# A change to a kernel

A Trainium2 kernel in Tile for eight cores. Each change is traced through the code before it is run; then its result is given, and at the end why.

## The inputs

From the reference program:

~~~python
kernel_name = 'mk_flamingo_gated_d1_seqx_r4_6e78ff'
~~~

The reference program's inputs, by name, type and shape, before any split over the cores:

~~~text
x: bfloat16 [16, 256, 512]
ctx_512: bfloat16 [16, 256, 128]
g_xattn: bfloat16 [1]
g_ffn: bfloat16 [1]
L0_xattn_Wq: bfloat16 [512, 512]
L0_xattn_Wkv_expand: bfloat16 [1024, 128]
L0_xattn_Wout: bfloat16 [512, 512]
L0_ffn_w_gate_up: bfloat16 [2816, 512]
L0_ffn_w_down: bfloat16 [512, 1408]
~~~

## The kernel

This version passes the check below. Lines that stand in the diff are not repeated here, as marked.

~~~python
import concourse.bass as bass
from concourse import mybir
from concourse.libnrt import (
    PhysicalAddress,
    get_dma_mask_from_physical,
    logical_to_physical_core_id,
)
F32 = mybir.dt.float32
BF16 = mybir.dt.bfloat16
F16 = mybir.dt.float16
ACTF = mybir.ActivationFunctionType
ALU = mybir.AluOpType
AX = mybir.AxisListType
P = 128
NT = 4
D = 512
L = 128
NH = 16
HD = 32
NI = 1408
NIT = NI // P
CH = NI // 4
MAGIC = 1536.0
QMAX = 127.0
QEPS = 1e-8
LNEPS = 1e-5
S1F = 4 * CH
# ... lines 28 to 33 stand in the diff
        "x": (r, None, None),
        "ctx_512": (r, None, None),
        "L0_ffn_w_gate_up": (r, None),
        "L0_ffn_w_down": (r, None),
    }
def kernel(tc, ins, outs):
    nc = tc.nc
    x, ctx = ins["x"], ins["ctx_512"]
    wq, wkv, wout = ins["L0_xattn_Wq"], ins["L0_xattn_Wkv_expand"], ins["L0_xattn_Wout"]
    w1, w2 = ins["L0_ffn_w_gate_up"], ins["L0_ffn_w_down"]
# ... lines 44 to 49 stand in the diff
        tc.tile_pool(name="small", bufs=4) as small,
        tc.tile_pool(name="mm", bufs=4, space=bass.MemoryType.PSUM) as mmp,
        tc.tile_pool(name="pair", bufs=2, space=bass.MemoryType.PSUM) as prp,
    ):
        x_sb = [const.tile([P, D], BF16, name=f"x_sb{t}") for t in range(NT)]
# ... lines 55 to 96 stand in the diff
                G.affine_select(
# ... lines 98 to 408 stand in the diff
                    first = arm.logical - rank
                    par = arm.node_id_4 & 1
                    dst = logical_to_physical_core_id(first, par, trn_type="TRN2")
                    pa = PhysicalAddress.from_phys(dst)
                    masks = [
                        get_dma_mask_from_physical(
                            logical_to_physical_core_id(first + r, par, trn_type="TRN2"), dst
                        )
                        for r in range(8)
                    ]
                    if rank == 0:
                        cc.wait_inc(
                            cc.sems[2 + i], sum(m.bit_count() for m in masks[1:]), acquire=[yrecv[i][:, 1:8, :]]
                        )
                        nc.sync.dma_start(out=outv[t][:, :, s0 * 64 : (s0 + n) * 64], in_=yrecv[i][:])
                    else:
                        cc.remote_dma(
                            yrecv[i][:, rank, :], yrecv[i][:, 0, :], remote_sem=cc.sems[2 + i],
                            pid=pa.pnc, routing_id=pa.rid, dma_engine_mask=masks[rank],
                        )
# ... lines 429 to 525 stand in the diff
~~~

## The check

Each version is built for the chip and then run in the instruction-level simulator with its race detector on. The run must end, and the outputs must be finite and agree with the reference within bounds. A version can fail by a data race, a semaphore race, a deadlock, NaN or inf, wrong values, a read of memory that it has not written, or a refusal by the build. The simulator fills memory that was never written with NaN and refuses most reads of bytes that still belong to an earlier tile. Tile gives a tile its slot at its first write; tiles of one tag take their slots in the order in which the code first writes them, while other ready work may be reordered; a deadlock over slots is found when the kernel is built.

## Change 1, to the kernel above

~~~diff
--- before.py
+++ after.py
@@ -28,6 +28,28 @@
 S2F = NIT * 64
 VW = HD + 1
 SCALE = 1.0 / float(HD) ** 0.5
+ORDER = """
+w1abs:V trctx:P ctxT_:A trwkv0:P trwkv1:P wkvT_0:A st_0:V wkvT_1:A kp00:P w1sc:V kp01:P rs0:G kT_00:A vp0:P w1a3:V
+trwq1:P w1a0:V w1a1:G kT_01:A w1a2:V trwq0:P xn_0:V vv_0:A wqT_1:V kp10:P xtr0:P wqT_0:V kT_10:A trwo0:P tanh:A
+xnT_0:V kp11:P w1b3:V trwo1:P woT_0:V kT_11:A w1d_3:G qp0:P st_2:V woT_1:A st_3:V vp2:P rs2:G qT_0:A vp3:P vp1:P
+vv_2:A xn_2:V sc000:P rs3:G w1b2:V vv_1:A w1b0:V sc001:P w1d_2:V ex000:A w1d_0:V xtr2:P xn_3:V w1b1:V ex001:A xtr3:P
+xnT_2:V w1d_1:G mk00:V qp2:P vv_3:A xnT_3:V mk01:V av00:P qT_2:A w2abs:V qp3:P sc201:P qT_3:A nm00:V av01:P ex201:A
+w2sc:V sc300:P st_1:V w1t1:P w1t0:P ex300:A mk21:G sc200:P w2a:V w1t3:P nm01:V slot1_0:A sc310:P rs1:G ex200:A
+slot1_3:V slot1_1:V atr0:P w2b:V av21:P ex310:A aT_0:V w1t2:P sc301:P mk20:V pj0:P slot1_2:A mk30:G w2d_:V ex301:A
+nm21:V w2t:P xn_1:V bca:G av20:P x2_0:V slot2_:A xtr1:P sc311:P nm20:V xnT_1:A bcb:G av30:P xm0:V xc_0:V ex311:A
+am0:V qp1:P sq0:A mk31:V atr2:P ve0:V nm30:V qT_1:A rr0:G av31:P aT_2:V ed0:V sc111:P mi0:V nm31:V sc110:P xa0:G
+ex111:A sx0:V pj2:P xq_0:V ex110:A mk11:V atr3:P xqt0:P x2_2:V aT_3:A sc101:P mk10:V xqT_0:A sc100:P ex101:A xm2:V
+pj3:P xc_2:V am2:V sq2:A av11:P x2_3:V ex100:A gu03:P ve2:V xm3:V nm11:V rr2:G xc_3:V ed2:V am3:V sq3:A av10:P mi2:V
+si03:A gu01:P ve3:V sx2:V xa2:G nm10:V rr3:G xq_2:V ed3:V atr1:P hm03:V si01:A xqt2:P aT_1:V xqT_2:A gu02:P hm01:V
+ha03:V ha01:V gu22:P mi3:V si02:A sx3:V xa3:G hm02:V xq_3:V pj1:P ha02:V si22:A hm22:V gu21:P x2_1:V ha22:V xm1:V
+gu20:P xc_1:V si21:A am1:V sq1:A hm21:V xqt3:P ve1:V ha21:V si20:A gu00:P rr1:G xqT_3:V ed1:V hm20:V mi1:V gu33:P
+ha20:V si00:A xa1:G sx1:V hm00:V xq_1:V gu23:P ha00:V si33:A hi0:V hm33:V xqt1:P hx0:V si23:A gu30:P co0:V xqT_1:V
+hq0:V hm23:V ht00:P si30:A ha33:V ht01:P hT00:V gu12:P hT01:A hm30:V ha23:V ha30:V dn0:P si12:A hi2:V hm12:V hx2:V
+ha12:V co2:V hq2:V gu13:P y0:V sd0:G ht21:P si13:A gu10:P hT21:V hm13:V ha13:V ht20:P si10:A gu11:P hT20:V hm10:V
+ha10:V dn2:P si11:A hm11:V ha11:V hi1:V hx1:V co1:V gu32:P hq1:V y2:V sd2:G ht10:P si32:A ht11:P hT10:V gu31:P
+hT11:V hm32:V ha32:V dn1:P si31:A hm31:V ha31:V hi3:V hx3:V co3:V hq3:V y1:V ht30:P ht31:P sd1:G hT30:V hT31:V dn4:P
+dn3:P y4:V sd4:G y3:V sd3:G
+"""
 def input_shard_spec():
     r = ("core_a", "core_b", "hbm")
     return {
@@ -44,6 +66,7 @@
     out = outs[0]
     groups = [list(range(8))]
     V, S, G, T = nc.vector, nc.scalar, nc.gpsimd, nc.tensor
+    by = {"V": V, "A": S, "G": G}
     with (
         tc.tile_pool(name="const", bufs=1) as const,
         tc.tile_pool(name="work", bufs=2) as work,
@@ -55,42 +78,98 @@
         ctx_sb = const.tile([P, 2, 2, L], BF16, name="ctx_sb")
         wq_sb = const.tile([P, 4, D], BF16, name="wq_sb")
         wkv_sb = const.tile([P, 2, 4, L], BF16, name="wkv_sb")
-        wout_sb = const.tile([P, 4, D], BF16, name="wout_sb")
+        wo_sb = const.tile([P, 4, D], BF16, name="wo_sb")
         w1_sb = const.tile([88, 4, D], BF16, name="w1_sb")
         w2_sb = const.tile([64, NI], BF16, name="w2_sb")
         gx = const.tile([P, 2], BF16, name="gx")
         tg = const.tile([P, 2], F32, name="tg")
         idb = const.tile([P, P], BF16, name="idb")
         idh = const.tile([P, P], F16, name="idh")
+        tri = const.tile([P, P], BF16, name="tri")
         mhalf = const.tile([P, 1], F32, name="mhalf")
-        tri = const.tile([P, P], BF16, name="tri")
-        warm = const.tile([P, 1], F32, name="warm")
+        junk = const.tile([P, 512], BF16, name="junk")
         slot1 = const.tile([P, S1F], BF16, name="slot1")
         all1 = const.tile([P, 8, S1F], BF16, name="all1")
         slot2 = const.tile([P, S2F], BF16, name="slot2")
         all2 = const.tile([P, 8, S2F], BF16, name="all2")
+        ctxT = const.tile([P, NT * P], BF16, name="ctxT")
+        wkvT = [const.tile([P, 4 * P], BF16, name=f"wkvT{h}") for h in range(2)]
+        wqT = const.tile([P, 4, D], BF16, name="wqT")
+        woT = const.tile([P, 4, D], BF16, name="woT")
+        kT = [const.tile([P, 4, 2 * P], BF16, name=f"kT{b}") for b in range(2)]
+        w1q = const.tile([88, 4, D], F16, name="w1q")
+        w1d = const.tile([88, 4, D], BF16, name="w1d")
+        w2q = const.tile([64, NI], F16, name="w2q")
+        w2d = const.tile([64, NI], BF16, name="w2d")
+        am_w = const.tile([P, 8], F32, name="am_w")
+        sc_w = const.tile([P, 8], F32, name="sc_w")
+        iv_w = const.tile([P, 8], F32, name="iv_w")
         pieces = [(0, 0, 8), (1, 0, 8), (2, 0, 8), (3, 0, 4), (3, 4, 4)]
         yrecv = [const.tile([P, 8, n * 64], BF16, name=f"yrecv{i}") for i, (_, _, n) in enumerate(pieces)]
-        def mm_tile(dt=F32):
-            return mmp.tile([P, 512 if dt == F32 else 1024], dt, name="mm", tag="mm")
-        def pair_tile():
-            return prp.tile([P, 2, 512], F32, name="pair", tag="pair")
+        def per_tile(shape, dt, nm):
+            return [const.tile(shape, dt, name=f"{nm}{t}") for t in range(NT)]
+        vv = per_tile([P, NH, VW], BF16, "vv")
+        xn = per_tile([P, D], BF16, "xn")
+        xnT = per_tile([P, 4, P], BF16, "xnT")
+        qT = per_tile([P, 4, P], BF16, "qT")
+        rz = per_tile([P, NH], F32, "rz")
+        asb = per_tile([P, D], BF16, "asb")
+        aT = per_tile([P, 4, P], BF16, "aT")
+        x2 = per_tile([P, D], F32, "x2")
+        xc = per_tile([P, D], F32, "xc")
+        xq = per_tile([P, D], F16, "xq")
+        xqT = per_tile([P, 4, P], BF16, "xqT")
+        st = per_tile([P, 32], F32, "st")
+        def stat(t, i, n=1):
+            return st[t][:, i : i + n]
+        BN, MV, VE, RS, SM, MEAN, SS, VE2, RS2, ESD, AM, M1, IV, SX, R1, ESX, AMC, AMH, M1H, IVH, SH, CO = (
+            0, 6, 8, 9, 10, 11, 12, 13, 14, 15, 16, 17, 18, 19, 20, 21, 22, 26, 27, 28, 29, 30,
+        )
+        ps = {}
+        def mm_tile(key, dt=F32):
+            ps[key] = mmp.tile([P, 512 if dt == F32 else 1024], dt, name="mm", tag="mm")
+            return ps[key]
+        def pair_tile(key):
+            ps[key] = prp.tile([P, 2, 512], F32, name="pair", tag="pair")
+            return ps[key]
+        def copy(e, o, i):
+            if e == "A":
+                S.copy(o, i)
+            else:
+                by[e].tensor_copy(out=o, in_=i)
+        def mul_add(e, o, i, scale, add):
+            if e == "A":
+                S.activation(o, i, ACTF.Copy, bias=add, scale=scale)
+            else:
+                by[e].tensor_scalar(out=o, in0=i, scalar1=scale, scalar2=add, op0=ALU.mult, op1=ALU.add)
+        def clamp(o):
+            V.tensor_scalar(
+                out=o, in0=o, scalar1=MAGIC - QMAX, scalar2=MAGIC + QMAX, op0=ALU.max, op1=ALU.min,
+            )
+        def transposes(dst, srcs, ident):
+            w = srcs[0].shape[0]
+            for i, s in enumerate(srcs):
+                T.transpose(dst[:, i * w : (i + 1) * w], s, ident)
         xf = x[:, :, :].rearrange("b (t p) f -> (b t) p f", p=P)
+        step = {}
+        def define(f):
+            step[f.__name__] = f
+            return f
         def loads():
             nc.sync.dma_start(out=w1_sb[:], in_=w1[:, :].rearrange("(c p) f -> p c f", p=88))
             nc.scalar.dma_start(out=ctx_sb[:], in_=ctx[:, :, :].rearrange("b (p t) f -> p b t f", t=2))
+            nc.sync.dma_start(out=x_sb[0][:], in_=xf[0])
             nc.scalar.dma_start(out=wkv_sb[:], in_=wkv[:, :].rearrange("(h p c) f -> p h c f", h=2, c=4))
-            nc.sync.dma_start(out=x_sb[0][:], in_=xf[0])
-            nc.scalar.dma_start(out=wq_sb[:], in_=wq[:, :].rearrange("(c p) f -> p c f", p=P))
+            nc.sync.dma_start(out=wq_sb[:], in_=wq[:, :].rearrange("(c p) f -> p c f", p=P))
             nc.sync.dma_start(out=x_sb[1][:], in_=xf[1])
-            nc.sync.dma_start(out=wout_sb[:], in_=wout[:, :].rearrange("(c p) f -> p c f", p=P))
+            nc.sync.dma_start(out=wo_sb[:], in_=wout[:, :].rearrange("(c p) f -> p c f", p=P))
             nc.sync.dma_start(out=gx[:, 0:1], in_=ins["g_xattn"][:].unsqueeze(0).to_broadcast([P, 1]))
             nc.sync.dma_start(out=gx[:, 1:2], in_=ins["g_ffn"][:].unsqueeze(0).to_broadcast([P, 1]))
             nc.sync.dma_start(out=w2_sb[:], in_=w2[:, :])
             nc.sync.dma_start(out=x_sb[2][:], in_=xf[2])
             nc.sync.dma_start(out=x_sb[3][:], in_=xf[3])
-        vv = [const.tile([P, NH, VW], BF16, name=f"vv{t}") for t in range(NT)]
         def consts():
+            G.memset(junk[:], 0.0)
             G.memset(mhalf[:], -0.5)
             for ident in (idb, idh):
                 G.memset(ident[:], 1.0)
@@ -98,311 +177,372 @@
                     out=ident[:], in_=ident[:], pattern=[[-1, P]], compare_op=ALU.is_equal,
                     fill=0.0, base=0, channel_multiplier=1,
                 )
-            S.activation(warm[:], mhalf[:], ACTF.Exp)
+            S.activation(iv_w[:, 7:8], mhalf[:], ACTF.Exp)
+            for t in range(NT):
+                G.memset(vv[t][:, :, HD : HD + 1], 1.0)
             G.memset(tri[:], 1.0)
             G.affine_select(
                 out=tri[:], in_=tri[:], pattern=[[1, P]], compare_op=ALU.is_ge, fill=0.0, base=0,
                 channel_multiplier=-1,
             )
-            for t in range(NT):
-                G.memset(vv[t][:, :, HD : HD + 1], 1.0)
-        def ln_stats(src, nm):
-            st = small.tile([P, 6], F32, name=f"st{nm}", tag="st")
-            mv = small.tile([P, 2], F32, name=f"mv{nm}", tag="mv")
-            ve = small.tile([P, 1], F32, name=f"ve{nm}", tag="ve")
-            rs = small.tile([P, 1], F32, name=f"rs{nm}", tag="rs")
-            V.bn_stats(out=st[:], in_=src)
-            V.bn_aggr(out=mv[:], in_=st[:])
-            V.tensor_scalar(out=ve[:], in0=mv[:, 1:2], scalar1=LNEPS, scalar2=None, op0=ALU.add)
-            G.tensor_tensor(out=rs[:], in0=ve[:], in1=mhalf[:], op=ALU.pow)
-            return mv, rs
-        xnT = [const.tile([P, 4, P], BF16, name=f"xnT{t}") for t in range(NT)]
-        lnv = {}
-        def ln1_stats(t):
-            lnv[t] = ln_stats(x_sb[t][:], "a")
-        def ln1_apply(t, evac):
-            mv, rs = lnv[t]
-            xn = work.tile([P, D], BF16, name="xn")
-            V.tensor_scalar(
-                out=xn[:], in0=x_sb[t][:], scalar1=mv[:, 0:1], scalar2=rs[:],
+        @define
+        def trctx(e):
+            transposes(mm_tile("ctx", BF16), [ctx_sb[:, b, t, :] for b in range(2) for t in range(2)], idb[:])
+        @define
+        def ctxT_(e):
+            copy(
+                e, ctxT[:].rearrange("l (b p t) -> l b t p", b=2, t=2),
+                ps["ctx"][:, 0:512].rearrange("l (b t p) -> l b t p", b=2, t=2),
+            )
+        @define
+        def trwkv(e, h):
+            transposes(mm_tile(("wkv", h), BF16), [wkv_sb[:, h, c, :] for c in range(4)], idb[:])
+        @define
+        def wkvT_(e, h):
+            copy(
+                e, wkvT[h][:].rearrange("l (p c) -> l c p", c=4),
+                ps["wkv", h][:, 0:512].rearrange("l (c p) -> l c p", c=4),
+            )
+        def tr_square(key, src, half):
+            ks = (2 * half, 2 * half + 1)
+            transposes(
+                mm_tile(key, BF16), [src[:, c, k * P : (k + 1) * P] for k in ks for c in range(4)], idb[:],
+            )
+        def square_out(e, key, dst, half):
+            copy(e, dst[:, 2 * half : 2 * half + 2, :].rearrange("p k o -> p (k o)"), ps[key][:])
+        @define
+        def trwq(e, h):
+            tr_square(("wq", h), wq_sb, h)
+        @define
+        def wqT_(e, h):
+            square_out(e, ("wq", h), wqT, h)
+        @define
+        def trwo(e, h):
+            tr_square(("wo", h), wo_sb, h)
+        @define
+        def woT_(e, h):
+            square_out(e, ("wo", h), woT, h)
+        @define
+        def tanh(e):
+            S.activation(tg[:], gx[:], ACTF.Tanh)
+        @define
+        def kp(e, b, h):
+            p = mm_tile(("k", b, h))
+            for mm in range(2):
+                m = 2 * h + mm
+                T.matmul(
+                    p[:, mm * 256 : (mm + 1) * 256], lhsT=wkvT[0][:, m * P : (m + 1) * P],
+                    rhs=ctxT[:, b * 256 : (b + 1) * 256], start=True, stop=True,
+                )
+        @define
+        def kT_(e, b, h):
+            copy(e, kT[b][:, 2 * h : 2 * h + 2, :].rearrange("p m q -> p (m q)"), ps["k", b, h][:])
+        @define
+        def vp(e, t):
+            T.matmul(
+                mm_tile(("v", t))[:], lhsT=ctxT[:, t * P : (t + 1) * P], rhs=wkvT[1][:], start=True, stop=True,
+            )
+        @define
+        def vv_(e, t):
+            copy(e, vv[t][:, :, 0:HD], ps["v", t][:].rearrange("p (h d) -> p h d", h=NH))
+        def row_scales(rows, c0, n):
+            V.tensor_scalar(
+                out=sc_w[:rows, c0 : c0 + n], in0=am_w[:rows, c0 : c0 + n], scalar1=1.0 / QMAX, scalar2=QEPS,
+                op0=ALU.mult, op1=ALU.max,
+            )
+            V.reciprocal(iv_w[:rows, c0 : c0 + n], sc_w[:rows, c0 : c0 + n])
+        def dequant(e, o, i, scale):
+            by[e].tensor_scalar(out=o, in0=i, scalar1=-MAGIC, scalar2=scale, op0=ALU.add, op1=ALU.mult)
+        @define
+        def w1abs(e):
+            V.tensor_reduce(
+                out=am_w[:88, 0:4], in_=w1_sb[:], axis=AX.X, op=ALU.max, apply_absolute_value=True,
+            )
+        @define
+        def w1sc(e):
+            row_scales(88, 0, 4)
+        @define
+        def w1a(e, c):
+            mul_add(e, w1q[:, c, :], w1_sb[:, c, :], iv_w[:88, c : c + 1], MAGIC)
+        @define
+        def w1b(e, c):
+            clamp(w1q[:, c, :])
+        @define
+        def w1d_(e, c):
+            dequant(e, w1d[:, c, :], w1q[:, c, :], sc_w[:88, c : c + 1])
+        @define
+        def w1t(e, k):
+            p = mm_tile(("w1", k), BF16)
+            transposes(p, [w1d[:, c, k * P : (k + 1) * P] for c in range(4)], idb[:88, :88])
+        @define
+        def slot1_(e, k):
+            copy(e, slot1[:, k * CH : (k + 1) * CH], ps["w1", k][:, 0:CH])
+        @define
+        def w2abs(e):
+            V.tensor_reduce(out=am_w[:64, 4:5], in_=w2_sb[:], axis=AX.X, op=ALU.max, apply_absolute_value=True)
+        @define
+        def w2sc(e):
+            row_scales(64, 4, 1)
+        @define
+        def w2a(e):
+            mul_add(e, w2q[:], w2_sb[:], iv_w[:64, 4:5], MAGIC)
+        @define
+        def w2b(e):
+            clamp(w2q[:])
+        @define
+        def w2d_(e):
+            dequant(e, w2d[:], w2q[:], sc_w[:64, 4:5])
+        @define
+        def w2t(e):
+            transposes(mm_tile("w2", BF16), [w2d[:, i * P : (i + 1) * P] for i in range(NIT)], idb[:64, :64])
+        @define
+        def slot2_(e):
+            copy(e, slot2[:], ps["w2"][:, 0:S2F])
+        @define
+        def st_(e, t):
+            V.bn_stats(out=stat(t, BN, 6), in_=x_sb[t][:])
+            V.bn_aggr(out=stat(t, MV, 2), in_=stat(t, BN, 6))
+            V.tensor_scalar(out=stat(t, VE), in0=stat(t, MV + 1), scalar1=LNEPS, scalar2=None, op0=ALU.add)
+        @define
+        def rs(e, t):
+            G.tensor_tensor(out=stat(t, RS), in0=stat(t, VE), in1=mhalf[:], op=ALU.pow)
+        @define
+        def xn_(e, t):
+            V.tensor_scalar(
+                out=xn[t][:], in0=x_sb[t][:], scalar1=stat(t, MV), scalar2=stat(t, RS),
                 op0=ALU.subtract, op1=ALU.mult,
             )
-            ps = mm_tile(BF16)
-            for k in range(4):
-                T.transpose(ps[:, k * P : (k + 1) * P], xn[:, k * P : (k + 1) * P], idb[:])
-            evac(xnT[t][:].rearrange("p k q -> p (k q)"), ps[:, 0:512])
-        def vcopy(o, i):
-            V.tensor_copy(out=o, in_=i)
-        ctxT = const.tile([P, NT * P], BF16, name="ctxT")
-        wkvT = [const.tile([P, 4 * P], BF16, name=f"wkvT{h}") for h in range(2)]
-        wqT = const.tile([P, 4, D], BF16, name="wqT")
-        woT = const.tile([P, 4, D], BF16, name="woT")
-        def tr_ctx():
-            ps = mm_tile(BF16)
-            for b in range(2):
-                for t in range(2):
-                    c = 2 * b + t
-                    T.transpose(ps[:, c * P : (c + 1) * P], ctx_sb[:, b, t, :], idb[:])
-            S.copy(
-                ctxT[:].rearrange("l (b p t) -> l b t p", b=2, t=2),
-                ps[:, 0:512].rearrange("l (b t p) -> l b t p", b=2, t=2),
-            )
-        def tr_wkv(h, evac):
-            ps = mm_tile(BF16)
-            for c in range(4):
-                T.transpose(ps[:, c * P : (c + 1) * P], wkv_sb[:, h, c, :], idb[:])
-            evac(
-                wkvT[h][:].rearrange("l (p c) -> l c p", c=4),
-                ps[:, 0:512].rearrange("l (c p) -> l c p", c=4),
-            )
-        def tr_square(src, dst, half, evac):
-            ps = mm_tile(BF16)
-            for kk in range(2):
-                k = half * 2 + kk
-                for c in range(4):
-                    T.transpose(
-                        ps[:, (kk * 4 + c) * P : (kk * 4 + c + 1) * P],
-                        src[:, c, k * P : (k + 1) * P], idb[:],
-                    )
-            evac(dst[:, 2 * half : 2 * half + 2, :].rearrange("p k o -> p (k o)"), ps[:])
-        kT = [const.tile([P, 4, 2 * P], BF16, name=f"kT{b}") for b in range(2)]
-        qT = [const.tile([P, 4, P], BF16, name=f"qT{t}") for t in range(NT)]
-        def kproj(b, evacs):
-            for h in range(2):
-                ps = mm_tile()
-                for mm in range(2):
-                    m = 2 * h + mm
-                    T.matmul(
-                        ps[:, mm * 256 : (mm + 1) * 256], lhsT=wkvT[0][:, m * P : (m + 1) * P],
-                        rhs=ctxT[:, b * 256 : (b + 1) * 256], start=True, stop=True,
-                    )
-                evacs[h](kT[b][:, 2 * h : 2 * h + 2, :].rearrange("p m q -> p (m q)"), ps[:])
-        def vproj(t, evac):
-            ps = mm_tile()
-            T.matmul(ps[:], lhsT=ctxT[:, t * P : (t + 1) * P], rhs=wkvT[1][:], start=True, stop=True)
-            evac(vv[t][:, :, 0:HD], ps[:].rearrange("p (h d) -> p h d", h=NH))
-        def qproj(t, evac):
-            ps = mm_tile()
+        def cols(src):
+            return [src[:, k * P : (k + 1) * P] for k in range(4)]
+        @define
+        def xtr(e, t):
+            transposes(mm_tile(("x", t), BF16), cols(xn[t]), idb[:])
+        @define
+        def xnT_(e, t):
+            copy(e, xnT[t][:].rearrange("p k q -> p (k q)"), ps["x", t][:, 0:512])
+        @define
+        def qp(e, t):
+            p = mm_tile(("q", t))
             for m in range(4):
                 for k in range(4):
                     T.matmul(
-                        ps[:, m * P : (m + 1) * P], lhsT=wqT[:, k, m * P : (m + 1) * P],
-                        rhs=xnT[t][:, k, :], start=(k == 0), stop=(k == 3),
+                        p[:, m * P : (m + 1) * P], lhsT=wqT[:, k, m * P : (m + 1) * P], rhs=xnT[t][:, k, :],
+                        start=(k == 0), stop=(k == 3),
                     )
-            evac(qT[t][:].rearrange("p m q -> p (m q)"), ps[:])
-        w1f = w1_sb[:].rearrange("p c f -> p (c f)")
-        wd1 = const.tile([88, 4 * D], BF16, name="wd1")
-        wq1 = const.tile([88, 4 * D], F16, name="wq1")
-        wd2 = const.tile([64, NI], BF16, name="wd2")
-        wq2 = const.tile([64, NI], F16, name="wq2")
-        am_w = const.tile([P, 8], F32, name="am_w")
-        sc_w = const.tile([P, 8], F32, name="sc_w")
-        iv_w = const.tile([P, 8], F32, name="iv_w")
-        def row_scales(rows, c0, n):
-            V.tensor_scalar(
-                out=sc_w[:rows, c0 : c0 + n], in0=am_w[:rows, c0 : c0 + n], scalar1=1.0 / QMAX, scalar2=QEPS,
-                op0=ALU.mult, op1=ALU.max,
-            )
-            V.reciprocal(iv_w[:rows, c0 : c0 + n], sc_w[:rows, c0 : c0 + n])
-        def quant(src, q, w, rows, c):
-            V.tensor_scalar(
-                out=q, in0=src, scalar1=iv_w[:rows, c : c + 1], scalar2=MAGIC, op0=ALU.mult, op1=ALU.add,
-            )
-            V.tensor_scalar(
-                out=q, in0=q, scalar1=MAGIC - QMAX, scalar2=MAGIC + QMAX, op0=ALU.max, op1=ALU.min,
-            )
-            V.tensor_scalar(
-                out=w, in0=q, scalar1=MAGIC, scalar2=sc_w[:rows, c : c + 1], op0=ALU.subtract, op1=ALU.mult,
-            )
-        def w1_absmax():
-            V.tensor_reduce(
-                out=am_w[:88, 0:4], in_=w1_sb[:], axis=AX.X, op=ALU.max, apply_absolute_value=True,
-            )
-            row_scales(88, 0, 4)
-        def w1_quant(c):
-            sl = slice(c * D, (c + 1) * D)
-            quant(w1f[:, sl], wq1[:, sl], wd1[:, sl], 88, c)
-        def w1_tr(k, evac):
-            ps = mm_tile(BF16)
-            for c in range(4):
-                T.transpose(
-                    ps[:, c * 88 : (c + 1) * 88], wd1[:, c * D + k * P : c * D + (k + 1) * P], idb[:88, :88],
-                )
-            evac(slot1[:, k * CH : (k + 1) * CH], ps[:, 0:CH])
-        def w2_absmax():
-            V.tensor_reduce(out=am_w[:64, 4:5], in_=w2_sb[:], axis=AX.X, op=ALU.max, apply_absolute_value=True)
-            row_scales(64, 4, 1)
-        def w2_quant():
-            quant(w2_sb[:], wq2[:], wd2[:], 64, 4)
-        def w2_tr(evac):
-            ps = mm_tile(BF16)
-            for i in range(NIT):
-                T.transpose(ps[:, i * 64 : (i + 1) * 64], wd2[:, i * P : (i + 1) * P], idb[:64, :64])
-            evac(slot2[:], ps[:, 0:S2F])
+        @define
+        def qT_(e, t):
+            copy(e, qT[t][:].rearrange("p m q -> p (m q)"), ps["q", t][:])
         pT = {}
-        def scores(t, kb, by_dve=()):
-            b, qt = t // 2, t % 2
-            for rp in range(2):
-                sps = pair_tile()
-                for hg in range(4):
-                    for jj in range(2):
-                        r = slice((2 * rp + jj) * HD, (2 * rp + jj + 1) * HD)
-                        T.matmul(
-                            sps[:, jj, hg * P : (hg + 1) * P], lhsT=kT[b][r, hg, kb * P : (kb + 1) * P],
-                            rhs=qT[t][r, hg, :], start=True, stop=True,
-                        )
-                p = work.tile([P, 8, P], BF16, name="pT", bufs=8)
-                S.activation(
-                    p[:].rearrange("p h q -> p (h q)"), sps[:].rearrange("p j c -> p (j c)"), ACTF.Exp, scale=SCALE,
-                )
-                if kb == qt and rp in by_dve:
-                    V.tensor_tensor(
-                        out=p[:], in0=p[:], in1=tri[:].unsqueeze(1).to_broadcast([P, 8, P]), op=ALU.mult,
-                    )
-                elif kb == qt:
-                    G.affine_select(
-                        out=p[:], in_=p[:], pattern=[[0, 8], [1, P]], compare_op=ALU.is_ge,
-                        fill=0.0, base=0, channel_multiplier=-1,
-                    )
-                pT[t, kb, rp] = p
-        rz = [const.tile([P, NH], F32, name=f"rz{t}") for t in range(NT)]
-        aT = [const.tile([P, 4, P], BF16, name=f"aT{t}") for t in range(NT)]
-        a_sb = {}
-        def av(t, rp):
-            b, qt = t // 2, t % 2
-            if rp == 0:
-                a_sb[t] = work.tile([P, D], BF16, name="a_sb")
-            ps = mm_tile()
-            o = ps[:, 0 : 8 * VW].rearrange("p (h d) -> p h d", h=8)
+        @define
+        def sc(e, t, kb, rp):
+            b = t // 2
+            p = pair_tile(("s", t, kb, rp))
             for hg in range(4):
                 for jj in range(2):
-                    h = 4 * hg + 2 * rp + jj
+                    r = slice((2 * rp + jj) * HD, (2 * rp + jj + 1) * HD)
+                    T.matmul(
+                        p[:, jj, hg * P : (hg + 1) * P], lhsT=kT[b][r, hg, kb * P : (kb + 1) * P],
+                        rhs=qT[t][r, hg, :], start=True, stop=True,
+                    )
+        @define
+        def ex(e, t, kb, rp):
+            p = pT[t, kb, rp] = work.tile([P, 8, P], BF16, name="pT", bufs=12)
+            S.activation(
+                p[:].rearrange("p h q -> p (h q)"), ps["s", t, kb, rp][:].rearrange("p j c -> p (j c)"), ACTF.Exp,
+                scale=SCALE,
+            )
+        @define
+        def mk(e, t, rp):
+            p = pT[t, t % 2, rp]
+            if e == "V":
+                V.tensor_tensor(out=p[:], in0=p[:], in1=tri[:].unsqueeze(1).to_broadcast([P, 8, P]), op=ALU.mult)
+            else:
+                G.affine_select(
+                    out=p[:], in_=p[:], pattern=[[0, 8], [1, P]], compare_op=ALU.is_ge, fill=0.0, base=0,
+                    channel_multiplier=-1,
+                )
+        @define
+        def av(e, t, rp):
+            b, qt = t // 2, t % 2
+            o = mm_tile(("av", t, rp))[:, 0 : 8 * VW].rearrange("p (h d) -> p h d", h=8)
+            for hg in range(4):
+                for jj in range(2):
                     for kb in range(qt + 1):
                         T.matmul(
-                            o[:, 2 * hg + jj, :], lhsT=pT[t, kb, rp][:, 4 * jj + hg, :], rhs=vv[2 * b + kb][:, h, :],
-                            start=(kb == 0), stop=(kb == qt),
+                            o[:, 2 * hg + jj, :], lhsT=pT[t, kb, rp][:, 4 * jj + hg, :],
+                            rhs=vv[2 * b + kb][:, 4 * hg + 2 * rp + jj, :], start=(kb == 0), stop=(kb == qt),
                         )
+        @define
+        def nm(e, t, rp):
+            o = ps["av", t, rp][:, 0 : 8 * VW].rearrange("p (h d) -> p h d", h=8)
             z = rz[t][:, rp * 8 : (rp + 1) * 8]
             V.reciprocal(z, o[:, :, HD])
             V.tensor_tensor(
-                out=a_sb[t][:].rearrange("p (g r d) -> p g r d", g=4, r=4)[:, :, 2 * rp : 2 * rp + 2, :],
+                out=asb[t][:].rearrange("p (g r d) -> p g r d", g=4, r=4)[:, :, 2 * rp : 2 * rp + 2, :],
                 in0=o[:, :, 0:HD].rearrange("p (g j) d -> p g j d", g=4),
                 in1=z.rearrange("p (g j) -> p g j", g=4).unsqueeze(3).to_broadcast([P, 4, 2, HD]), op=ALU.mult,
             )
-        def a_tr(t, evac):
-            ps = mm_tile(BF16)
-            for k in range(4):
-                T.transpose(ps[:, k * P : (k + 1) * P], a_sb[t][:, k * P : (k + 1) * P], idb[:])
-            evac(aT[t][:].rearrange("p k q -> p (k q)"), ps[:, 0:512])
-        x2 = [const.tile([P, D], F32, name=f"x2_{t}") for t in range(NT)]
-        xqT = [const.tile([P, 4, P], BF16, name=f"xqT{t}") for t in range(NT)]
-        sx = [const.tile([P, 1], F32, name=f"sx{t}") for t in range(NT)]
-        esx = [const.tile([P, 1], F32, name=f"esx{t}") for t in range(NT)]
-        xq = {}
-        def stat(nm):
-            return small.tile([P, 1], F32, name=nm, tag=nm)
-        def proj(t):
-            ps = mm_tile()
+        @define
+        def atr(e, t):
+            transposes(mm_tile(("a", t), BF16), cols(asb[t]), idb[:])
+        @define
+        def aT_(e, t):
+            copy(e, aT[t][:].rearrange("p k q -> p (k q)"), ps["a", t][:, 0:512])
+        @define
+        def pj(e, t):
+            p = mm_tile(("p", t))
             for hg in range(4):
-                T.matmul(ps[:], lhsT=aT[t][:, hg, :], rhs=woT[:, hg, :], start=(hg == 0), stop=(hg == 3))
-            sm = stat("sm")
+                T.matmul(p[:], lhsT=aT[t][:, hg, :], rhs=woT[:, hg, :], start=(hg == 0), stop=(hg == 3))
+        @define
+        def x2_(e, t):
             V.scalar_tensor_tensor(
-                out=x2[t][:], in0=ps[:], scalar=tg[:, 0:1], in1=x_sb[t][:], op0=ALU.mult, op1=ALU.add,
-                accum_out=sm[:],
-            )
-            lnv[t] = sm
-        def ln2(t):
-            mean, ss, ve, rs, esd, am, m1, iv, r1 = map(stat, ("mean", "ss", "ve", "rs", "esd", "amx", "m1", "ivx", "r1"))
-            V.tensor_scalar(out=mean[:], in0=lnv[t][:], scalar1=1.0 / D, scalar2=None, op0=ALU.mult)
-            xc = work.tile([P, D], F32, name="xc")
-            V.tensor_scalar(out=xc[:], in0=x2[t][:], scalar1=mean[:], scalar2=None, op0=ALU.subtract)
-            sq = work.tile([P, D], BF16, name="sq")
-            S.activation(sq[:], xc[:], ACTF.Square, accum_out=ss[:])
-            V.tensor_reduce(out=am[:], in_=xc[:], axis=AX.X, op=ALU.max, apply_absolute_value=True)
-            V.tensor_scalar(out=ve[:], in0=ss[:], scalar1=1.0 / D, scalar2=LNEPS, op0=ALU.mult, op1=ALU.add)
-            G.tensor_tensor(out=rs[:], in0=ve[:], in1=mhalf[:], op=ALU.pow)
-            V.tensor_scalar(out=esd[:], in0=ve[:], scalar1=rs[:], scalar2=QEPS, op0=ALU.mult, op1=ALU.mult)
-            V.tensor_scalar(out=m1[:], in0=am[:], scalar1=1.0 / QMAX, scalar2=esd[:], op0=ALU.mult, op1=ALU.max)
-            V.reciprocal(iv[:], m1[:])
-            q = work.tile([P, D], F16, name="xq")
-            V.tensor_scalar(out=q[:], in0=xc[:], scalar1=iv[:], scalar2=MAGIC, op0=ALU.mult, op1=ALU.add)
-            V.tensor_scalar(
-                out=q[:], in0=q[:], scalar1=MAGIC - QMAX, scalar2=MAGIC + QMAX, op0=ALU.max, op1=ALU.min,
-            )
-            V.tensor_tensor(out=sx[t][:], in0=m1[:], in1=rs[:], op=ALU.mult)
-            V.reciprocal(r1[:], sx[t][:])
-            V.tensor_scalar(out=esx[t][:], in0=r1[:], scalar1=QEPS, scalar2=None, op0=ALU.mult)
-            xq[t] = q
-        def xq_tr(t, act):
-            pq = mm_tile(F16)
-            for k in range(4):
-                T.transpose(pq[:, k * P : (k + 1) * P], xq[t][:, k * P : (k + 1) * P], idh[:])
-            o = xqT[t][:].rearrange("p k q -> p (k q)")
-            if act:
-                S.activation(o, pq[:, 0:512], ACTF.Copy, bias=-MAGIC)
+                out=x2[t][:], in0=ps["p", t][:], scalar=tg[:, 0:1], in1=x_sb[t][:], op0=ALU.mult, op1=ALU.add,
+                accum_out=stat(t, SM),
+            )
+        @define
+        def xm(e, t):
+            V.tensor_scalar(out=stat(t, MEAN), in0=stat(t, SM), scalar1=1.0 / D, scalar2=None, op0=ALU.mult)
+        @define
+        def xc_(e, t):
+            V.tensor_scalar(out=xc[t][:], in0=x2[t][:], scalar1=stat(t, MEAN), scalar2=None, op0=ALU.subtract)
+        @define
+        def sq(e, t):
+            o = work.tile([P, D], BF16, name="sq")
+            S.activation(o[:], xc[t][:], ACTF.Square, accum_out=stat(t, SS))
+        @define
+        def am(e, t):
+            V.tensor_reduce(out=stat(t, AM), in_=xc[t][:], axis=AX.X, op=ALU.max, apply_absolute_value=True)
+        @define
+        def ve(e, t):
+            V.tensor_scalar(
+                out=stat(t, VE2), in0=stat(t, SS), scalar1=1.0 / D, scalar2=LNEPS, op0=ALU.mult, op1=ALU.add,
+            )
+        @define
+        def rr(e, t):
+            G.tensor_tensor(out=stat(t, RS2), in0=stat(t, VE2), in1=mhalf[:], op=ALU.pow)
+        @define
+        def ed(e, t):
+            V.tensor_scalar(
+                out=stat(t, ESD), in0=stat(t, VE2), scalar1=stat(t, RS2), scalar2=QEPS, op0=ALU.mult, op1=ALU.mult,
+            )
+        @define
+        def mi(e, t):
+            V.tensor_scalar(
+                out=stat(t, M1), in0=stat(t, AM), scalar1=1.0 / QMAX, scalar2=stat(t, ESD), op0=ALU.mult, op1=ALU.max,
+            )
+            V.reciprocal(stat(t, IV), stat(t, M1))
+        @define
+        def xa(e, t):
+            mul_add(e, xq[t][:], xc[t][:], stat(t, IV), MAGIC)
+        @define
+        def xq_(e, t):
+            clamp(xq[t][:])
+        @define
+        def sx(e, t):
+            V.tensor_tensor(out=stat(t, SX), in0=stat(t, M1), in1=stat(t, RS2), op=ALU.mult)
+            V.reciprocal(stat(t, R1), stat(t, SX))
+            V.tensor_scalar(out=stat(t, ESX), in0=stat(t, R1), scalar1=QEPS, scalar2=None, op0=ALU.mult)
+        @define
+        def xqt(e, t):
+            transposes(mm_tile(("xq", t), F16), cols(xq[t]), idh[:])
+        def less_magic(e, o, i):
+            if e == "A":
+                S.activation(o, i, ACTF.Copy, bias=-MAGIC)
             else:
-                V.tensor_scalar(out=o, in0=pq[:, 0:512], scalar1=MAGIC, scalar2=None, op0=ALU.subtract)
-        hs, amc, hq, hqT, co = {}, {}, {}, {}, {}
-        def gate_up(t, c):
-            if c == 0:
-                hs[t] = work.tile([P, NI], BF16, name="h")
-                amc[t] = small.tile([P, 4], F32, name="amc", tag="amc")
-            gu = pair_tile()
+                V.tensor_scalar(out=o, in0=i, scalar1=MAGIC, scalar2=None, op0=ALU.subtract)
+        @define
+        def xqT_(e, t):
+            less_magic(e, xqT[t][:].rearrange("p k q -> p (k q)"), ps["xq", t][:, 0:512])
+        h, hx_, hqT, sg = {}, {}, {}, {}
+        @define
+        def gu(e, t, c):
+            p = pair_tile(("gu", t, c))
             for j in range(2):
                 for k in range(4):
                     T.matmul(
-                        gu[:, j, 0:CH], lhsT=xqT[t][:, k, :], rhs=all1[:, 4 * j + c, k * CH : (k + 1) * CH],
+                        p[:, j, 0:CH], lhsT=xqT[t][:, k, :], rhs=all1[:, 4 * j + c, k * CH : (k + 1) * CH],
                         start=(k == 0), stop=(k == 3),
                     )
-            hc = hs[t][:, c * CH : (c + 1) * CH]
-            sg = work.tile([P, CH], BF16, name="sg", bufs=3)
-            S.activation(sg[:], gu[:, 0, 0:CH], ACTF.Silu, scale=sx[t][:])
-            V.tensor_tensor(out=hc, in0=sg[:], in1=gu[:, 1, 0:CH], op=ALU.mult)
-            V.tensor_reduce(out=amc[t][:, c : c + 1], in_=hc, axis=AX.X, op=ALU.max, apply_absolute_value=True)
-        def h_quant(t):
-            am, m1, iv, sh = map(stat, ("amh", "m1h", "ivh", "sh"))
-            V.tensor_reduce(out=am[:], in_=amc[t][:], axis=AX.X, op=ALU.max)
-            V.tensor_scalar(out=m1[:], in0=am[:], scalar1=1.0 / QMAX, scalar2=esx[t][:], op0=ALU.mult, op1=ALU.max)
-            V.reciprocal(iv[:], m1[:])
-            q = work.tile([P, NI], F16, name="hq")
-            V.tensor_scalar(out=q[:], in0=hs[t][:], scalar1=iv[:], scalar2=MAGIC, op0=ALU.mult, op1=ALU.add)
-            V.tensor_scalar(
-                out=q[:], in0=q[:], scalar1=MAGIC - QMAX, scalar2=MAGIC + QMAX, op0=ALU.max, op1=ALU.min,
-            )
-            V.tensor_tensor(out=sh[:], in0=m1[:], in1=sx[t][:], op=ALU.mult)
-            co[t] = stat("co")
-            V.tensor_tensor(out=co[t][:], in0=sh[:], in1=tg[:, 1:2], op=ALU.mult)
-            hq[t] = q
-            hqT[t] = [work.tile([P, 6, P], BF16, name=f"hqT{j}") for j in range(2)]
-        def h_tr(t):
-            for j, (lo, hi) in enumerate(((0, 6), (6, NIT))):
-                ps = mm_tile(F16)
-                for i in range(lo, hi):
-                    T.transpose(ps[:, (i - lo) * P : (i - lo + 1) * P], hq[t][:, i * P : (i + 1) * P], idh[:])
-                S.activation(
-                    hqT[t][j][:, 0 : hi - lo, :].rearrange("p i q -> p (i q)"), ps[:, 0 : (hi - lo) * P], ACTF.Copy,
-                    bias=-MAGIC,
+        @define
+        def si(e, t, c):
+            o = sg[t, c] = work.tile([P, CH], BF16, name="sg", bufs=4)
+            S.activation(o[:], ps["gu", t, c][:, 0, 0:CH], ACTF.Silu, scale=stat(t, SX))
+        @define
+        def hm(e, t, c):
+            if t not in h:
+                h[t] = work.tile([P, NI], BF16, name="h", bufs=3)
+            V.tensor_tensor(
+                out=h[t][:, c * CH : (c + 1) * CH], in0=sg[t, c][:], in1=ps["gu", t, c][:, 1, 0:CH], op=ALU.mult,
+            )
+        @define
+        def ha(e, t, c):
+            V.tensor_reduce(
+                out=stat(t, AMC + c), in_=h[t][:, c * CH : (c + 1) * CH], axis=AX.X, op=ALU.max,
+                apply_absolute_value=True,
+            )
+        @define
+        def hi(e, t):
+            V.tensor_reduce(out=stat(t, AMH), in_=stat(t, AMC, 4), axis=AX.X, op=ALU.max)
+            V.tensor_scalar(
+                out=stat(t, M1H), in0=stat(t, AMH), scalar1=1.0 / QMAX, scalar2=stat(t, ESX), op0=ALU.mult, op1=ALU.max,
+            )
+            V.reciprocal(stat(t, IVH), stat(t, M1H))
+        @define
+        def hx(e, t):
+            hx_[t] = work.tile([P, NI], F16, name="hx")
+            mul_add(e, hx_[t][:], h[t][:], stat(t, IVH), MAGIC)
+        @define
+        def hq(e, t):
+            clamp(hx_[t][:])
+        @define
+        def co(e, t):
+            V.tensor_tensor(out=stat(t, SH), in0=stat(t, M1H), in1=stat(t, SX), op=ALU.mult)
+            V.tensor_tensor(out=stat(t, CO), in0=stat(t, SH), in1=tg[:, 1:2], op=ALU.mult)
+        halves = ((0, 6), (6, NIT))
+        @define
+        def ht(e, t, j):
+            lo, hi_ = halves[j]
+            transposes(mm_tile(("ht", t, j), F16), [hx_[t][:, i * P : (i + 1) * P] for i in range(lo, hi_)], idh[:])
+        @define
+        def hT(e, t, j):
+            lo, hi_ = halves[j]
+            o = hqT[t, j] = work.tile([P, 6, P], BF16, name=f"hqT{j}", bufs=3)
+            n = hi_ - lo
+            less_magic(e, o[:, 0:n, :].rearrange("p i q -> p (i q)"), ps["ht", t, j][:, 0 : n * P])
+        @define
+        def dn(e, i):
+            t, s0, n = pieces[i]
+            p = mm_tile(("dn", i))
+            for k in range(NIT):
+                T.matmul(
+                    p[:, 0 : n * 64], lhsT=hqT[t, k // 6][:, k % 6, :],
+                    rhs=all2[:, s0 : s0 + n, k * 64 : (k + 1) * 64], start=(k == 0), stop=(k == NIT - 1),
                 )
-        def down(i):
+        @define
+        def y(e, i):
             t, s0, n = pieces[i]
             w = n * 64
-            ps = mm_tile()
-            for k in range(NIT):
-                T.matmul(
-                    ps[:, 0:w], lhsT=hqT[t][k // 6][:, k % 6, :], rhs=all2[:, s0 : s0 + n, k * 64 : (k + 1) * 64],
-                    start=(k == 0), stop=(k == NIT - 1),
-                )
             V.scalar_tensor_tensor(
-                out=yrecv[i][:, 0, :], in0=ps[:, 0:w], scalar=co[t][:], in1=x2[t][:, s0 * 64 : s0 * 64 + w],
-                op0=ALU.mult, op1=ALU.add,
+                out=yrecv[i][:, 0, :], in0=ps["dn", i][:, 0:w], scalar=stat(t, CO),
+                in1=x2[t][:, s0 * 64 : s0 * 64 + w], op0=ALU.mult, op1=ALU.add,
             )
         outv = out[:, :, :].flatten().rearrange("(r t p f) -> t p r f", r=8, t=NT, p=P)
         with tc.collective(
             replica_groups=groups,
-            shared_outs=[all1[:], all2[:]] + [y[:] for y in yrecv],
+            shared_outs=[all1[:], all2[:]] + [y_[:] for y_ in yrecv],
             sems=2 + len(pieces),
         ) as cc:
-            def send(i):
+            def all_gather(i, dst, src):
+                inc = cc.remote_dma_broadcast_einops(dst[:], src[:], remote_sem=cc.sems[i], repeat="R p f -> S p R f")
+                cc.wait_inc(cc.sems[i], inc, acquire=[dst[:]])
+            @define
+            def bca(e):
+                all_gather(0, all1, slot1)
+            @define
+            def bcb(e):
+                all_gather(1, all2, slot2)
+            @define
+            def sd(e, i):
                 t, s0, n = pieces[i]
                 for arm in tc.SwitchCoreId([mybir.EngineType.Pool, mybir.EngineType.SP], n=256):
                     rank = arm.logical % 8
@@ -429,97 +569,7 @@
             with tc.manual_schedule():
                 loads()
                 consts()
-                tr_ctx()
-                tr_wkv(0, S.copy)
-                w1_absmax()
-                tr_wkv(1, vcopy)
-                ln1_stats(0)
-                w1_quant(0)
-                kproj(0, [S.copy, S.copy])
-                tr_square(wq_sb, wqT, 0, S.copy)
-                tr_square(wq_sb, wqT, 1, S.copy)
-                ln1_apply(0, vcopy)
-                w1_quant(1)
-                w1_quant(2)
-                qproj(0, S.copy)
-                w1_quant(3)
-                scores(0, 0, by_dve=(1,))
-                w1_tr(0, vcopy)
-                w1_tr(1, S.copy)
-                w1_tr(2, vcopy)
-                w1_tr(3, S.copy)
-                inc1 = cc.remote_dma_broadcast_einops(all1[:], slot1[:], remote_sem=cc.sems[0], repeat="R p f -> S p R f")
-                cc.wait_inc(cc.sems[0], inc1, acquire=[all1[:]])
-                vproj(0, vcopy)
-                ln1_stats(1)
-                av(0, 0)
-                av(0, 1)
-                tr_square(wout_sb, woT, 0, S.copy)
-                ln1_apply(1, vcopy)
-                a_tr(0, vcopy)
-                tr_square(wout_sb, woT, 1, vcopy)
-                qproj(1, S.copy)
-                S.activation(tg[:], gx[:], ACTF.Tanh)
-                proj(0)
-                scores(1, 0)
-                scores(1, 1, by_dve=(1,))
-                ln2(0)
-                vproj(1, vcopy)
-                xq_tr(0, False)
-            w2_absmax()
-            w2_quant()
-            w2_tr(S.copy)
-            inc2 = cc.remote_dma_broadcast_einops(all2[:], slot2[:], remote_sem=cc.sems[1], repeat="R p f -> S p R f")
-            cc.wait_inc(cc.sems[1], inc2, acquire=[all2[:]])
-            av(1, 0)
-            av(1, 1)
-            a_tr(1, vcopy)
-            for c in range(4): gate_up(0, c)
-            proj(1)
-            ln1_stats(2)
-            ln1_stats(3)
-            ln1_apply(2, S.copy)
-            ln1_apply(3, S.copy)
-            kproj(1, [S.copy, S.copy])
-            ln2(1)
-            xq_tr(1, False)
-            h_quant(0)
-            qproj(2, S.copy)
-            scores(2, 0)
-            qproj(3, S.copy)
-            scores(3, 0)
-            scores(3, 1)
-            vproj(2, S.copy)
-            vproj(3, S.copy)
-            h_tr(0)
-            av(2, 0)
-            av(2, 1)
-            a_tr(2, vcopy)
-            down(0)
-            for c in range(4): gate_up(1, c)
-            send(0)
-            av(3, 0)
-            av(3, 1)
-            a_tr(3, vcopy)
-            proj(2)
-            ln2(2)
-            xq_tr(2, True)
-            proj(3)
-            ln2(3)
-            xq_tr(3, True)
-            h_quant(1)
-            for c in range(4): gate_up(2, c)
-            h_tr(1)
-            down(1)
-            send(1)
-            h_quant(2)
-            for c in range(4): gate_up(3, c)
-            h_tr(2)
-            h_quant(3)
-            down(2)
-            send(2)
-            h_tr(3)
-            down(3)
-            send(3)
-            down(4)
-            send(4)
+                for word in ORDER.split():
+                    name, e = word.split(":")
+                    base = name.rstrip("0123456789") if name not in step else name
+                    step[base](e[0], *map(int, name[len(base) :]))
~~~

### Trace

1. Hunks in order.
   - Hunk 1 adds the `ORDER` text.
   - Hunk 2 adds the map `by`.
   - Hunk 3 renames `wout_sb`, replaces `warm` by column 7 of `iv_w`, and adds `junk` (filled by Pool). It moves `xn`, `asb`, `xc`, `xq` and the statistics from rotating tiles to four fixed tiles each in `const`, and keys PSUM tiles in `ps`.
   - Hunk 4 turns each computation into a `@define`d step. It changes `pT` to 12 buffers, `sg` to 4, `h` to 3 and both `hqT` tags to 3. Some work goes to Pool, and `bca`, `bcb` and `sd` become steps.
   - Hunk 5 replaces the call list by a loop over `ORDER`, all inside `tc.manual_schedule()`.

2. Does every word reach a step with the right arguments? `base = name.rstrip("0123456789") if name not in step else name`. `w1abs`, `w2a`, `w2t` and `tanh` are in `step`, so they take no index. `w1d_3` gives `w1d_` and 3; `x2_0` gives `x2_` and 0; `sc201` gives `sc` and 2, 0, 1; `y4` gives `y` and 4. The comprehension uses `y_`, and lists such as `xn` keep names distinct from functions such as `xn_`. No step loses its name.

3. Do the statistics overlap? The tuple has 22 names and 22 values. `BN` takes columns 0-5, `MV` 6-7, `AMC` 22-25, and `CO` is 30, inside 32 columns. They are disjoint. `hi` reads `AMC` after `ha03 ha01 ha02 ha00` for t=0, after 22, 21, 20, 23 for t=2, after 12, 13, 10, 11 for t=1 and after 33, 30, 32, 31 for t=3. All four columns are written each time.

4. Four `mm` slots: can a PE step need a slot whose reader is later? At the start `trctx` is freed by `ctxT_`, then `trwkv0/1` by `wkvT_0/1`. Next `kp01`, `vp0`, `trwq1` are live; after `kT_01`, `trwq0` makes three again. In the middle, `av01`, `w1t1`, `w1t0`, `w1t3` fill all four, and the next `mm` writer is `atr0`, after `nm01`, `slot1_0`, `slot1_3` and `slot1_1`. Later, `p0`, `w2`, `av20` are three, and `x2_0` and `slot2_` precede `xtr1`. In the tail `dn4` and `dn3` are live after `hT30 hT31`. The count never exceeds four.

5. Two `pair` slots, with two banks each: `sc200` and `sc310` are live together, and `ex200`, `ex310` precede `sc301`. `sc111`, `sc110` are freed before `sc101`. `gu03`, `gu01` are live; `hm03` precedes `gu02`. `gu20`, `gu00` are live after `hm21`, and `hm20` precedes `gu33`. `gu10` and `gu11` are live after `hm13`; `hm10` and `hm11` precede `gu32` and its successor. Four banks plus four is eight, and no slot cycle appears.

6. Rotating work tiles. The `ex` words are exactly twelve (000, 001, 201, 300, 200, 310, 301, 311, 111, 110, 101, 100), so `pT` with 12 buffers is never reused. `h` starts in the order 0, 2, 3, 1; the fourth start, `hm12`, follows `hx0`, the last reader of h[0]. `hx` runs 0, 2, 1, 3: `hx1` follows `ht00` and `ht01`, and `hx3` follows `ht21` and `ht20`. `hqT0` runs 0, 2, 1, 3, and `dn0` precedes `hT30`. The order is consistent.

7. Is a value read before its writer? `kp00` follows `ctxT_` and `wkvT_0`. `qp0` follows `wqT_1`, `wqT_0` and `xnT_0`. `w1t1` follows `w1d_3`, `w1d_2`, `w1d_0`, `w1d_1`, each after its `w1a` and `w1b`. `av30` follows `ex300`, `mk30`, `vv_2` and `vv_3`; `av11` follows `ex101` and `mk11`. `bca` follows `slot1_0`, `_3`, `_1`, `_2`, and `bcb` follows `slot2_`. `gu03` follows `bca` and `xqT_0`. Each masked block is written by its `ex` first. No missing writer is found.

8. Are operands legal? The Pool steps `w1a1`, `w1d_3`, `w1d_1`, `xa`, `rr`, `mk21`, `mk30` touch only SBUF. `nm`, `hm`, `x2_` and `y` each take one PSUM tensor input. `transposes` uses `w = srcs[0].shape[0]`: 88 for `w1t` gives 352 columns, 64 for `w2t` gives 704 and 128 for `ht` gives at most 768, all under 1024. These pass.

9. How much SBUF do the fixed tiles need? Bytes per partition:
   - Inputs: `x_sb` 4096, `ctx_sb` 1024, `wq_sb` 4096, `wkv_sb` 2048, `wo_sb` 4096, `w1_sb` 4096, `w2_sb` 2816; sum 22272.
   - `idb`, `idh`, `tri` 768 and `junk` 1024: 24064.
   - `slot1` 2816, `all1` 22528, `slot2` 1408, `all2` 11264: 62080.
   - `ctxT` 1024, `wkvT` 2048, `wqT` 4096, `woT` 4096, `kT` 4096: 77440.
   - `w1q`, `w1d` 8192, `w2q`, `w2d` 5632: 91264.
   - `yrecv`, three of 8192 and two of 4096: 124032.
   - `vv` 4224, `xn`, `xnT`, `qT` 12288, `rz` 256, `asb`, `aT` 8192: 148992.
   - `x2`, `xc` 16384, `xq`, `xqT` 8192, `st` 512: 174080, before a few tiny tiles.

10. The `work` pool: `pT` 12 x 2048 = 24576, `sq` 2048, `sg` 4 x 704 = 2816, `h` 3 x 2816 = 8448, `hx` 5632, `hqT0` and `hqT1` 3 x 1536 each = 9216. The sum is 52736, and the total is 226816.

11. Against the limit: the Trainium skill's page "SBUF — State Buffer" gives 224 KiB active and about 208 KiB usable after a 16 KiB scratch for DMA descriptors, which is 212992. The new total is about 13.8 KB over that, and 2560 bytes under the raw 229376. As a control, the earlier version's fixed tiles come to about 152064 and its `work` tiles to 48192, about 200 KB, plus 2 to 3 KB of small statistics; that fits 208 KiB. The increase comes mainly from four fixed `xc`, `xn`, `asb`, `xq`, twelve `pT`, and the third `h` and `hqT`. All `const` tiles have distinct names at `bufs=1`, so none shares space, and `work` is open at the same time.

12. Remaining places: Pool executes the switch in `sd` and the gathers in the same order on every core, and both gathers send before any core's `sd0`, so no cross-core cycle shows. Whether `tc.SwitchCoreId` may stand inside `manual_schedule` is not shown in the code.

13. Weighing: dependencies, PSUM slots and numeric formulas all close. The space sum is the one fault, and it would be met first, at allocation. The forecast is a refusal for lack of SBUF; the doubt is whether the 16 KiB scratch is really withheld here, since without it the total would just fit.

Verdict before the run: the build refuses it (chance of passing: 32 in 100).

### Result

The version was refused by the build.

~~~text
ValueError: Not enough space for pool "work" with 51.5 kb per partition, max_allocated=0 in MemoryType.SB. There was 37.65625 kb per partition left
Pool allocated at kernel.py:82
~~~

## Trying a fix

Steps 9 to 11 found this. The message's 51.5 kb is step 10's 52736 bytes for pool "work"; 37.65625 kb left is 38560 bytes. A repair must free 14176 bytes. Cutting `pT` from twelve to four frees 16384 without touching fixed tiles, because `ORDER` never holds more than four `pT` live.

~~~diff
--- before.py
+++ after.py
@@ -347,5 +347,5 @@
         @define
         def ex(e, t, kb, rp):
-            p = pT[t, kb, rp] = work.tile([P, 8, P], BF16, name="pT", bufs=12)
+            p = pT[t, kb, rp] = work.tile([P, 8, P], BF16, name="pT", bufs=4)
             S.activation(
                 p[:].rearrange("p h q -> p (h q)"), ps["s", t, kb, rp][:].rearrange("p j c -> p (j c)"), ACTF.Exp,
~~~

`work` falls to 36352 bytes, 2208 under the 38560 left. Reuse is the new risk: `ex200` needs `av00`, `ex310` needs `av01`, `ex301` needs `av21`, `ex311` needs `av20`, and `ex111` to `ex100` need at latest `av31`. Each stands earlier in `ORDER`, so every slot wait points backwards and no cycle forms. No printed step draws on pool `small` now. The remaining doubt is a fault hidden by the refusal, such as `tc.SwitchCoreId` inside `tc.manual_schedule()`; a pass is more likely than not. Chance of passing: 73 in 100.

The patched version passed the check.

The run confirms that cutting `pT` to four fits the space and builds without a deadlock; the patched version was not run on a chip. The patch cures the fault. It gives up the change's twelve `pT` buffers, even the eight of the first kernel, so a later `ex` may wait for an earlier `av`. Another place to save is the four fixed tiles each of `xn`, `asb`, `xc` and `xq`.

## Why change 1 failed

The rule comes from the message: when a pool is allocated, what it needs per partition must fit in the space that the pools before it leave. Before the change, `xn`, `a_sb`, `xc` and `xq` rotated two deep in `work` and `pT` had eight buffers, so the large tiles of both pools came to 200256 bytes, within the limit. The change holds four fixed tiles of each of these four in `const` and raises `pT` to twelve buffers and `h` and `hqT` to three, so `work` needed 52736 bytes where `const` left 38560.

On a chip. The build refuses this version, so no program exists and nothing reaches a chip.

The trace in hindsight. The forecast was right, and steps 9 to 11 decided it. Step 9's 174080 is 352 bytes below what the message implies under a 208 KiB limit. The six tiny tiles, padded to 32 bytes each or a multiple, make 192 of them; the printed code does not show where the other 160 go. With that difference, step 11's excess of 13824 bytes becomes the 14176 of the cause.

The result settles step 13's doubt about the scratch: under the raw 229376 the pool would have had 54944 bytes and fitted, so the 16 KiB is withheld. Step 12 left open whether `tc.SwitchCoreId` may stand inside `tc.manual_schedule()`. The patched version keeps it there, in `sd`, and passes, so it may.

To carry over. When a change turns rotating work tiles into per-tile constants or raises `bufs`, sum every pool in bytes and compare with the 208 KiB per partition left after the descriptor scratch, not with 224 KiB.
